# A change to a kernel

A Trainium2 kernel in raw Bass. Each change is traced through the code before it is run; then its result is given, and at the end why.

## The inputs

From the reference program:

~~~python
kernel_name = 'mk_adaln_d1_jaxref_r8_24d72a'
~~~

The reference program's inputs, by name, type and shape:

~~~text
L0_attn_x: float32 [8, 512, 128]
L0_attn_Wqkv: float32 [128, 384]
L0_attn_bqkv: float32 [384]
L0_attn_Wout: float32 [128, 128]
L0_attn_bout: float32 [128]
L0_attn_omega: float32 [2, 16, 8, 32]
L0_attn_quad_nodes: float32 [2]
L0_attn_quad_weights: float32 [2]
L0_ffn_positions: int32 [128]
L0_ffn_theta: float32 [32]
L0_ffn_gamma1: float32 [128]
L0_ffn_gamma2: float32 [128]
L0_ffn_q_w: float32 [128, 1024]
L0_ffn_q_b: float32 [1024]
L0_ffn_k_w: float32 [128, 1024]
L0_ffn_k_b: float32 [1024]
L0_ffn_v_w: float32 [128, 1024]
L0_ffn_v_b: float32 [1024]
L0_ffn_o_w: float32 [1024, 128]
L0_ffn_o_b: float32 [128]
L0_ffn_router_w: float32 [128, 31]
L0_ffn_router_b: float32 [31]
L0_ffn_sh_w1: float32 [128, 128]
L0_ffn_sh_b1: float32 [128]
L0_ffn_sh_w2: float32 [128, 128]
L0_ffn_sh_b2: float32 [128]
L0_ffn_re_w1: float32 [31, 128, 128]
L0_ffn_re_b1: float32 [31, 128]
L0_ffn_re_w2: float32 [31, 128, 128]
L0_ffn_re_b2: float32 [31, 128]
L0_c: float32 [8, 128]
L0_wmod: float32 [128, 768]
~~~

## The kernel

This version passes the check below. Parts that the changes do not touch are left out, as marked.

~~~python
from contextlib import ExitStack
from itertools import count as count_from
import numpy as np
import concourse.bass as bass
from concourse import mybir
F32 = mybir.dt.float32
BF16 = mybir.dt.bfloat16
U32 = mybir.dt.uint32
I32 = mybir.dt.int32
F32R = mybir.dt.float32r
ALU = mybir.AluOpType
ACT = mybir.ActivationFunctionType
AX = mybir.AxisListType.X
P = 128
D = 128
NB, SEQ = 8, 512
TB = SEQ // P
NT = NB * TB
# ... lines 19 to 22 left out
HALF = 2
HP = APAIR // HALF
# ... lines 25 to 29 left out
CLIP = 20.0
EXP_LOW = float(np.exp(-CLIP))
SETS = NB * HALF
AUNITS = SETS * TB
NR = NE - 1
ROWS = NT * P
STEP = 4
# ... lines 37 to 41 left out
WROW = 2 * P + 1
RING = 4
USED = (ROWS * TOPK + NR * (P - 1)) // P
assert USED <= TILES and X_ROWS >= NR * ROWS + P
BIG = 1e30
C_ID, C_MASKA, C_MASKB, C_IOTA, C_EIOTA, C_KEEP, C_SIGN, C_END = np.cumsum(
# ... lines 48 to 54 stand in the diff
TWO_PI = (_HI, _MID, float(np.float32(2 * np.pi - _HI - _MID)))
PI_UNDER = 3.1415925
def one(t, i):
    return t[:, bass.ds(i, 1), :].squeeze(1)
def wait_apart(eng, sem, value):
    eng.wait_ge(sem, value)
    eng.nop(nofuse=True)
def build_block(nc, a, out):
    ctx = ExitStack()
    with ctx:
        def sb(name, shape, dt=F32, where=ctx):
            return where.enter_context(nc.sbuf_tensor(name, shape, dt))
        def sem(name):
            return ctx.enter_context(nc.semaphore(name))
        bank = [ctx.enter_context(nc.psum_tensor(f"bank{i}", [P, 512], F32)) for i in range(5)]
        pt_banks = ctx.enter_context(nc.psum_tensor("pt_banks", [P, 2, 512], F32))
        bank += [pt_banks[:, 0], pt_banks[:, 1], ctx.enter_context(nc.psum_tensor("bank7", [P, 512], F32))]
        x_all = sb("x_all", [P, NT, D])
        mod_store = sb("mod_store", [P, 6, NB, D])
        mod_all = mod_store[:].rearrange("p k b d -> p b k d")
        slab_q = sb("slab_q", [P, NT * P])
        slab_k = sb("slab_k", [P, NT * P])
        slab_v = sb("slab_v", [P, NT * D])
        slab_x = sb("slab_x", [P, NT * P])
        ao_all = sb("ao_all", [P, NT, D])
        const = sb("const", [P, C_END])
        rows = sb("rows", [P, R_END])
        cols = sb("cols", [P, K_END])
        sel_src = sb("sel_src", [3 * NE, NE])
        ident_bf = sb("ident_bf", [P, P], BF16)
# ... lines 85 to 94 left out
        ident = const[:, C_ID:C_ID + P]
        mask_a = const[:, C_MASKA:C_MASKA + P]
        mask_b = const[:, C_MASKB:C_MASKB + SEQ]
        root2s, neg_s, wfeat, eps_col = (small[:, i:i + 1] for i in range(4))
        top = small[:, 4:5]
        bias_qkv = cols[:, K_QKV:K_QKV + PAIR * 3].rearrange("p (a k) -> p a k", k=3)
        v_all = slab_v[:].rearrange("p (n d) -> p n d", d=D)
# ... lines 102 to 116 left out
        gate_banks = [const[:, C_IOTA + P:C_IOTA + 4 * P], rows[:, R_BQKV:R_BQKV + 4 * P]]
        gates = [w[:, b * P:(b + 1) * P].rearrange("p (t e) -> p t e", e=NE) for w, n in zip(gate_banks, (3, 4)) for b in range(n)]
        region, filled = const[:, C_KEEP:C_KEEP + NE], spot[:, 0:NE]
# ... lines 120 to 127 left out
        rope = sb("rope", [P, 2, SEQ], where=wab)
        wa = ExitStack()
        wa_qkv = sb("wa_qkv", [P, 3 * D], where=wa)
        wa_out = sb("wa_out", [P, D], where=wa)
        omega_bd = sb("omega_bd", [P, APAIR * P], where=wa)
        kf = sb("kf", [P, HALF, HP, SEQ], where=wa)
        bias_hl = sb("bias_hl", [64, 3 * D], where=wa)
# ... lines 135 to 142 stand in the diff
        ang, turns = angles[:, 0], angles[:, 1]
        v_one = sb("v_one", [P, TB, AH, 32], where=wa)
        c_t = sb("c_t", [P, NB], where=wa)
        c_e = sb("c_e", [P, NB], where=wa)
        sil = sb("sil", [P, NB], where=wa)
        stats = sb("stats", [P, NT, 6], where=wa)
        mv = sb("mv", [P, NT, 2], where=wa)
        std = sb("std", [P, NT], where=wa)
        ms = sb("ms", [P, TT], where=wa)
        spare = sb("spare", [P, 2 * P], where=wa)
        gabout = spare[:, 0:D]
        sq_qkn = sb("sq_qkn", [P, 2, TB, 2 * D], where=wa)
        sq, qkn = sq_qkn[:, 0], sq_qkn[:, 1]
# ... lines 156 to 162 left out
        att_t = [slab_k[:, b * SEQ:(b + 1) * SEQ] for b in range(NB)]
        gated = [slab_q[:, b * SEQ:(b + 1) * SEQ].rearrange("p (t d) -> p t d", t=TB) for b in range(NB)]
# ... lines 165 to 169 left out
        x_hl = sb("x_hl", [P, 2, 2, SEQ], where=wb)
        raw = slab_k[:, 0:4 * SEQ].rearrange("p (k q) -> p k q", k=4)
        q_rot = slab_k[:, 4 * SEQ:6 * SEQ].rearrange("p (j q) -> p j q", j=2)
        k_rot = slab_k[:, 6 * SEQ:8 * SEQ].rearrange("p (j q) -> p j q", j=2)
        q_hl = sb("q_hl", [P, 2, 2, SEQ], where=wb)
        k_hl = sb("k_hl", [P, 2, 2, SEQ], where=wb)
        part = slab_q[:, 0:4 * SEQ].rearrange("p (k q) -> p k q", k=4)
        mod4 = mod_store[:, 4].rearrange("p b d -> p (b d)")
        prob = [w.rearrange("p (h q) -> p h q", h=2) for w in (slab_q[:, 15 * P * 2:16 * P * 2], mod4[:, SEQ:2 * SEQ],
                                                               slab_q[:, 6 * SEQ:6 * SEQ + 3 * P * 2], slab_q[:, 4 * SEQ:6 * SEQ])]
# ... lines 180 to 183 left out
        ctx_t = sb("ctx_t", [P, PAIR, SEQ], where=wb)
        v_sb = mod_store[:, 0:4].rearrange("p k b d -> p (k b d)").rearrange("p (j t d) -> p j t d", j=2, t=TB)
        rb_sb = mod4[:, 0:SEQ]
# ... lines 187 to 192 left out
        gates_t = sb("gates_t", [NE, SEQ])
# ... lines 194 to 210 left out
        sh_sum = slab_q[:, 6 * SEQ:7 * SEQ].rearrange("p (t d) -> p t d", d=D)
        x_t = slab_k[:, 0:2 * SEQ].rearrange("p (j q) -> p j q", j=2)
        hid = slab_k[:, 2 * SEQ:4 * SEQ].rearrange("p (j q) -> p j q", j=2)
        sh_hid = slab_k[:, 4 * SEQ:5 * SEQ]
        sh_w = slab_v[:, RING * SEQ:RING * SEQ + 2 * P].rearrange("p (k d) -> p k d", k=2)
        picked = [picks[:, r] for r in range(RING // 2)] + [
            slab_x[:, r * TB * TOPK * D:(r + 1) * TB * TOPK * D].rearrange("p (t d) -> p t d", t=TB) for r in range(RING // 2)]
        y_sb = slab_v[:, 0:RING * SEQ].rearrange("p (r t d) -> p r t d", r=RING, d=D)
        ld_const, ld_mod, ld_x, ld_wa, ld_wb = (sem(n) for n in ("ld_const", "ld_mod", "ld_x", "ld_wa", "ld_wb"))
        su_exp, su_dve, su_mod_mm, su_mod_ev, su_sin, su_pool, su_modfix = (
            sem(n) for n in ("su_exp", "su_dve", "su_mod_mm", "su_mod_ev", "su_sin", "su_pool", "su_modfix"))
# ... lines 222 to 227 left out
        a1_dve, ln_var, ln_std, h_ready, hT_done, hT_ready, qkv_done, qkv_ready, ss_ready, nrm_ready, \
            qkn_ready, qknT_done, qknT_saved, x_plus, v_saved = (
                sem("a1_" + n) for n in ("dve", "ln_var", "ln_std", "h_ready", "hT_done", "hT_ready",
                                         "qkv_done", "qkv_ready", "ss_ready", "nrm_ready", "qkn_ready",
                                         "qknT_done", "qknT_saved", "x_plus", "v_saved"))
# ... lines 233 to 255 left out
        a3_dve, a3_var, a3_std, a3_ms, a3_rms, xn_ready, xnT_done, xnT_saved, ao_set = (
            sem("a3_" + n) for n in ("dve", "var", "std", "ms", "rms", "xn_ready", "xnT_done", "xnT_saved",
                                     "ao_set"))
        qk_link, sq_ready, bias_link = (sem("a1_qk_link"), sem("a1_sq_ready"), sem("a1_bias_link"))
        N_STATS, N_ROOT, N_FIRST, N_SECOND, N_SQUARE, N_SCALE, N_TURN, N_BIAS = 9, 10, 11, 12, 13, 21, 22, 23
        def norm_at(n, first):
            b, r = divmod(n - first, HALF * TB)
            return b if r == 0 and 0 <= b < NB and n < AUNITS else None
        def norm_left(first):
            return [b for b in range(NB) if b * HALF * TB + first >= AUNITS]
# ... lines 266 to 285 left out
        def batch_at(u, first):
            b, r = divmod(u - first, PAIR)
            return b if r == 0 and 0 <= b < NB and u < UNITS else None
        def left_at_end(first):
            return [b for b in range(NB) if b * PAIR + first >= UNITS]
# ... lines 291 to 303 left out
        two_added, out_link, out_ready = (sem("c_" + n) for n in ("two_added", "out_link", "out_ready"))
        y_out = sem("c_stored")
        x_dram = a["x"].rearrange("b (t p) d -> p (b t) d", p=P)
        out_dram = out.rearrange("b (t p) d -> p (b t) d", p=P)
        @block.sync
# ... lines 309 to 321 stand in the diff
            sp.dma_start(wo[:], a["wo"]).then_inc(ld_wb, 16)
            sp.dma_start(wr[:], a["wr"]).then_inc(ld_wb, 16)
            sp.dma_start(b2[:], a["b2"]).then_inc(ld_wb, 16)
            sp.wait_ge(ld_wb, 48)
            sp.wait_ge(zeroed, 1)
# ... lines 327 to 330 left out
            for k, w in enumerate((a["w1"], a["w2"])):
                sp.dma_start(w_rows[:, :, k * P:(k + 1) * P].rearrange("e p d -> p e d"),
                             w.rearrange("p (e d) -> p e d", e=NE)).then_inc(w_laid, 16)
            sp.dma_start(w_rows[:, :, 2 * P:WROW].rearrange("e p o -> p (e o)"), cols[:, K_B1:K_B1 + NE],
                         allow_slow_non_contiguous=True).then_inc(w_laid, 16)
            sp.wait_ge(v_set, NT)
# ... lines 337 to 367 left out
            for k, w in enumerate((a["w1"], a["w2"])):
# ... lines 369 to 373 left out
            def fetch_half(i, t):
                row = sp.snap(sp_rows[t], min_val=0, max_val=NR * ROWS)
                sp.dma_start(w_in[:, i % RING, t, :], w_rows[bass.ds(row // ROWS, 1)].squeeze(0)).then_inc(tile_in[i % RING], 16)
# ... lines 377 to 380 left out
            for i in range(STEPS):
# ... lines 382 to 390 left out
                for t in range(tiles_in(i)):
                    row = sp.snap(sp_rows[t], min_val=0, max_val=NR * ROWS)
                    sp.dma_start(x_in[:, r, t, :], x_rows[bass.ds(row, P), :]).then_inc(tile_in[r], 16)
# ... lines 394 to 400 left out
            for b in range(NB):
                sp.wait_ge(out_ready, b + 1)
                sp.dma_start(out_dram[:, b * TB:(b + 1) * TB, :], x_all[:, b * TB:(b + 1) * TB, :]).then_inc(y_out, 16)
# ... lines 404 to 407 left out
        def _(pool):
            nc.gpsimd.memset(slab_x[:, 0:ZERO_ROWS * ROW], 0.0).then_inc(zeroed, 1)
            nc.gpsimd.memset(state[:], 0.0)
            nc.gpsimd.memset(v_one[:], 0.0).then_inc(su_pool, 1)
            pool.wait_ge(su_pool, 1)
            nc.gpsimd.memset(v_one[:, :, :, AHD:AHD + 1], 1.0).then_inc(su_pool, 1)
            nc.gpsimd.memset(eps_col, 1e-5).then_inc(su_pool, 1)
# ... lines 415 to 430 stand in the diff
            def output_bias(b):
                pool.wait_ge(xnT_done, b + 1)
                ab = ao_all[:, b * TB:(b + 1) * TB, :]
                nc.gpsimd.tensor_tensor(ab, ab, rows[:, R_OB:R_OB + D].unsqueeze(1).to_broadcast([P, TB, D]), ALU.add).then_inc(ao_set, 1)
            def clip_below(f, c):
                s, is_q = divmod(f, 2)
                pool.wait_ge(exp_done, f * HP + c + 1)
                if is_q:
                    nc.gpsimd.tensor_scalar(qf[:, s % HALF, c], qf[:, s % HALF, c], EXP_LOW, wfeat, ALU.max, ALU.mult).then_inc(qw_ready, 1)
                else:
                    nc.gpsimd.tensor_scalar(kf[:, s % HALF, c], kf[:, s % HALF, c], EXP_LOW, None, ALU.max).then_inc(kf_ready, 1)
            pool.wait_ge(v_saved, NB)
            pool.wait_ge(su_dve, SU_STEPS)
# ... lines 444 to 457 left out
            nc.gpsimd.tensor_tensor(w_hl[:, 1, :, 0:2].bitcast(F32R), w_src[:, :, 0:2], w_hl[:, 0, :, 0:2], ALU.subtract)
# ... lines 459 to 462 left out
            def x_low(b):
                pool.wait_ge(x_hi, b + 1)
                nc.gpsimd.tensor_tensor(x_hl[:, b % 2, 1].bitcast(F32R), slab_x[:, b * SEQ:(b + 1) * SEQ], x_hl[:, b % 2, 0],
                                        ALU.subtract).then_inc(x_lo, 1)
# ... lines 467 to 472 left out
            def low_part(which, u):
                pool.wait_ge(qk_hi, u * 2 + (which + 1))
                hl = (q_hl, k_hl)[which][:, u % 2]
                nc.gpsimd.tensor_tensor(hl[:, 1].bitcast(F32R), (q_rot, k_rot)[which][:, u % 2, :], hl[:, 0],
                                        ALU.subtract).then_inc(qk_lo, 1)
            def send(b, k):
# ... lines 479 to 485 left out
                for t in range(TB):
                    at = t * TOPK + k
                    nc.gpsimd.indirect_dma_start(x_rows, bass.IndirectOffsetOnAxis(dest[:, b % 2, at:at + 1], 0),
# ... lines 489 to 514 left out
            for b in (NB - 2, NB - 1):
# ... lines 516 to 518 left out
                for n in range(TB * TOPK):
                    nc.gpsimd.indirect_dma_start(x_rows, bass.IndirectOffsetOnAxis(to[:, n:n + 1], 0),
                                                 rows_end[:, b % 2, n // TOPK, n % TOPK, :], None).then_inc(sent[b % 2], 16)
            add_an(NB - 1, rows_end[:, 1, :, 0, 0:D])
            for i in range(STEPS):
# ... lines 524 to 526 left out
                for t in range(tiles_in(i)):
                    nc.gpsimd.indirect_dma_start(y_rows, bass.IndirectOffsetOnAxis(slot_id[:, r, t:t + 1].bitcast(U32), 0),
                                                 y_sb[:, r, t, :], None).then_inc(y_gone[r], 16)
            for b in range(NB):
                pool.wait_ge(picked_in[b % RING], 16 * (b // RING + 1))
                y3 = picked[b % RING]
# ... lines 533 to 538 stand in the diff
                b, half = divmod(n, 2)
                act.wait_ge(su_mod_mm, n + 1)
# ... lines 541 to 551 stand in the diff
            def save_h(g):
# ... lines 553 to 582 stand in the diff
                    act.wait_ge(h2_ready, b)
                nc.scalar.activation(std[:, 0:TB], mv[:, 0:TB, 1], ACT.Sqrt, bias=eps_col).then_inc(a3_std, 1)
            def norm_squares(b):
                act.wait_ge(h2_ready, b + 1)
                if b == 0:
                    act.wait_ge(x_clear, 80)
                if b >= 2:
                    act.wait_ge(xn_ready, b - 1)
                for t in range(TB):
                    at = b % 2 * TB + t
                    m = nc.scalar.activation(slab_x[:, (b * TB + t) * P:(b * TB + t + 1) * P], ao_all[:, b * TB + t, :], ACT.Square,
                                             accum_out=ms[:, at:at + 1])
                m.then_inc(a3_ms, 1)
            def rms_root(b):
                act.wait_ge(a3_ms, b + 1)
                m = ms[:, b % 2 * TB:(b % 2 + 1) * TB]
                nc.scalar.activation(m, m, ACT.Sqrt, bias=eps_col, scale=1.0 / D).then_inc(a3_rms, 1)
            def save_xn(b, turned):
                act.wait_ge(xnT_done, b + 1)
                nc.scalar.activation(slab_x[:, b * SEQ:(b + 1) * SEQ], turned[:], ACT.Copy).then_inc(xnT_saved, 1)
            def feature_exp(f, c):
                s, is_q = divmod(f, 2)
                act.wait_ge(min_done, f * HP + c + 1)
                e = (kf, qf)[is_q][:, s % HALF, c]
                nc.scalar.activation(e, e, ACT.Exp, bias=neg_s).then_inc(exp_done, 1)
            def save_kT(n):
# ... lines 609 to 611 left out
                nc.scalar.activation(kf_tok[:, n % 2].rearrange("p a b -> p (a b)"), bank[4][:],
                                     ACT.Copy).then_inc(kT_ready, 1)
            def save_o(n):
# ... lines 615 to 617 left out
                nc.scalar.activation(o_t, o_bank, ACT.Copy).then_inc(oT_ready, 1)
            def save_att(b):
                act.wait_ge(attT_done, b + 1)
                nc.scalar.activation(att_t[b], bank[4][:], ACT.Copy).then_inc(attT_ready, 1)
            act.wait_ge(su_dve, SU_STEPS)
            act.wait_ge(su_sin, 3)
            act.wait_ge(v_saved, NB)
# ... lines 625 to 652 left out
            nc.scalar.activation(w_src[:, :, 0, :], w_src[:, :, 0, :], ACT.Copy, scale=-0.125).then_inc(w_split, 1)
# ... lines 654 to 656 left out
            nc.scalar.activation(w_hl[:, 0].bitcast(F32R), w_src, ACT.Copy).then_inc(w_split, 1)
# ... lines 658 to 663 left out
            def x_high(b):
# ... lines 665 to 667 left out
                nc.scalar.activation(x_hl[:, b % 2, 0].bitcast(F32R), slab_x[:, b * SEQ:(b + 1) * SEQ], ACT.Copy).then_inc(x_hi, 1)
# ... lines 669 to 676 left out
            def save_pt(u, t):
                act.wait_ge(pT_done, 8 * u + 2 * t + 2)
                nc.scalar.activation(pt[:, :, 0:t + 1, t * P:(t + 1) * P],
                                     pt_banks[:, :, 0:(t + 1) * P].rearrange("p h (k q) -> p h k q", q=P),
                                     ACT.Copy).then_inc(pT_ready, 1)
# ... lines 682 to 687 left out
            def t_square(b, t, squared):
# ... lines 689 to 696 left out
                nc.scalar.activation(squared[:, t], ao_all[:, b * TB + t, :], ACT.Square, accum_out=t_ms[:, t:t + 1]).then_inc(t_msd, 1)
            def t_root(b):
                act.wait_ge(t_msd, (b + 1) * TB)
                nc.scalar.activation(t_ms[:], t_ms[:], ACT.Sqrt, bias=eps_col, scale=1.0 / D).then_inc(t_rms, 1)
# ... lines 701 to 704 left out
            def save_an(b):
                act.wait_ge(x_lo, b + 1)
                act.wait_ge(anT_done, b + 1)
                nc.scalar.activation(an_t[:, b, :], bank[int(b == NB - 1)][:], ACT.Copy).then_inc(anT_ready, 1)
# ... lines 709 to 748 left out
            def copy_rows(b, first, an):
                act.wait_ge(an_ready, b + 1)
                nc.scalar.activation(rows_end[:, b % 2, :, first:TOPK, 0:D], an.unsqueeze(2).to_broadcast([P, TB, TOPK - first, D]),
                                     ACT.Copy).then_inc(copied3, 1)
# ... lines 753 to 765 left out
            def shared_hidden(b):
# ... lines 767 to 769 left out
                nc.scalar.activation(gates_t[:], bank[7][0:NE, :], ACT.Copy).then_inc(gT_ready, 1)
                act.wait_ge(sh_up, b + 1)
                nc.scalar.activation(sh_hid, bank[6][:], ACT.Gelu, bias=cols[:, K_B1 + NR:K_B1 + NE]).then_inc(sh_act, 1)
            act_rows = [ctx.enter_context(act.register(f"act_row{t}")) for t in range(STEP // 2)]
            def fetch_w(i):
# ... lines 775 to 777 left out
                for t in range(STEP // 2, tiles_in(i)):
                    row = act.snap(act_rows[t - STEP // 2], min_val=0, max_val=NR * ROWS)
                    act.dma_start(w_in[:, i % RING, t, :], w_rows[bass.ds(row // ROWS, 1)].squeeze(0)).then_inc(tile_in[i % RING], 16)
# ... lines 781 to 797 left out
        def _(pe):
            def mm(o, l, r, start=True, stop=True, **kw):
                return nc.tensor.matmul(o, l, r, start=start, stop=stop, **kw)
            pe.wait_ge(su_dve, 3)
# ... lines 802 to 809 left out
            def turn_h(g):
                pe.wait_ge(h_ready, g + 1)
                for t in range(TB):
                    m = nc.tensor.transpose(bank[0][:, t * P:(t + 1) * P], hrow[:, t, :], ident)
                m.then_inc(hT_done, 1)
            def make_qkv(g):
                pe.wait_ge(hT_ready, g + 1)
                for t in range(TB):
                    out = bank[1 + t][:, 0:3 * D]
                    mm(out, thirty2nds[:].bitcast(F32R), bias_hl[:].bitcast(F32R), stop=False)
                    mm(out, h_t[:, t * P:(t + 1) * P], wa_qkv[:], start=False).then_inc(qkv_done, 1)
            def turn_qk(g):
                pe.wait_ge(qkn_ready, g + 1)
                for n in range(2):
                    for t in range(TB):
                        m = nc.tensor.transpose(bank[5 + n][:, t * P:(t + 1) * P], qkn[:, t, n * D:(n + 1) * D], ident)
# ... lines 826 to 837 stand in the diff
                if f:
                    pe.wait_ge(min_done, f * HP)
                for c in range(HP):
                    rs = slice(32 * c, 32 * c + 32)
                    p = HALF * c + s % HALF
                    mm(bank[c][:], omega_bd[rs, p * P:(p + 1) * P],
                       (slab_k, slab_q)[is_q][rs, s // HALF * SEQ:(s // HALF + 1) * SEQ]).then_inc(feat_done, 1)
            def turn_k(n):
# ... lines 846 to 857 left out
                for c in range(HP):
                    m = nc.tensor.transpose(bank[4][:, c * P:(c + 1) * P], kf[:, j, c, t * P:(t + 1) * P], ident)
                m.then_inc(kT_done, 1)
            def products(n):
# ... lines 862 to 867 left out
                for c in range(HP):
                    for par in range(2):
                        rs = slice(64 * par, 64 * par + 64)
                        m = mm(bank[5 + par][:, c * P:(c + 1) * P], kf[rs, j, c, t * P:(t + 1) * P], qf[rs, j, c, t * P:(t + 1) * P])
# ... lines 872 to 907 left out
            def turn_o(n):
                pe.wait_ge(oT_ready, n + 1)
                for slot in range(2):
                    m = nc.tensor.transpose(o_bank[:, slot * P:(slot + 1) * P], o_t[:, slot * P:(slot + 1) * P], ident)
                m.then_inc(o2_done, 1)
            def turn_att(b):
# ... lines 914 to 916 left out
                for t in range(TB):
                    m = nc.tensor.transpose(bank[4][:, t * P:(t + 1) * P], att[:, t], ident)
# ... lines 919 to 925 left out
            def turn_xn(b, to):
                pe.wait_ge(xn_ready, b + 1)
                for t in range(TB):
                    m = nc.tensor.transpose(to[:, t * P:(t + 1) * P], ao_all[:, b * TB + t, :], ident)
# ... lines 930 to 934 left out
            pe.wait_ge(qknT_saved, 2 * NB)
# ... lines 936 to 965 left out
            def project_qk(n, u):
# ... lines 967 to 978 left out
                for k, (wp, xp) in enumerate(((0, 0), (1, 0), (0, 1))):
# ... lines 980 to 1024 left out
            def turn_inverse(u):
                pe.wait_ge(p_inv, u + 1)
                pe.wait_ge(v_ready, min(u + TB, UNITS))
                nc.tensor.transpose(bank[2][0:2 * TB, 0:P], rinv[:, u % 2].rearrange("p t h -> p (t h)"), ident).then_inc(inv_done, 1)
# ... lines 1029 to 1050 left out
            def turn_an(b, to, an=None):
# ... lines 1052 to 1054 left out
                for t in range(TB):
                    m = nc.tensor.transpose(to[:, t * P:(t + 1) * P], t_rows[:, b % 2, t, 0:D] if an is None else an[:, t], ident)
# ... lines 1057 to 1062 left out
            def ranks(b, to):
                pe.wait_ge(t_set, 1)
                pe.wait_ge(chosen_ready, b + 1)
                flat = chosen.rearrange("p t e -> p (t e)")
                for s in range(TB):
                    mm(to[:, s * NE:TB * NE], before_bf if s == 0 else ones_bf, flat[:, 0:(TB - s) * NE],
                       start=s == 0, stop=False, skip_group_check=True)
                for s in range(TB):
                    m = mm(to[:, TB * NE:(TB + 1) * NE], ones_bf, flat[:, s * NE:(s + 1) * NE],
                           start=False, stop=s == TB - 1, skip_group_check=True)
                m.then_inc(rank_done, 1)
            def routing(u):
                for first, work_on in ((T_TURN, turn_an), (T_LOGIT, logits), (T_RANK, ranks)):
                    b = batch_at(u, first)
# ... lines 1077 to 1131 left out
            for k in range(2):
                m = mm(bank[6 + k][:, 0:TILES], of_tile[:, k:k + 1].to_broadcast([P, P]), ident)
# ... lines 1134 to 1136 left out
            def shared_up(b):
                if b:
                    pe.wait_ge(sh_link, b * 2)
                for t in range(TB):
                    m = nc.tensor.transpose(bank[7][0:NE, t * P:(t + 1) * P], gates[b][:, t, :], ident)
# ... lines 1142 to 1155 left out
            def turn_x(i):
# ... lines 1157 to 1161 left out
                for t in range(tiles_in(i)):
                    m = nc.tensor.transpose(bank[i % 2][:, t * P:(t + 1) * P], x_in[:, i % RING, t, 0:D], ident)
# ... lines 1164 to 1192 left out
        def _(dve):
            v = nc.vector
            def link(ins, s, at):
                ins.then_inc(s, 1)
                dve.wait_ge(s, at)
            dve.wait_ge(ld_mod, 32)
            dve.wait_ge(su_exp, 1)
# ... lines 1200 to 1231 stand in the diff
                m.then_inc(chain, 1)
                wait_apart(dve, chain, at)
# ... lines 1234 to 1295 stand in the diff
            v.tensor_tensor(rows[:, R_OB:R_OB + D], rows[:, R_OB:R_OB + D], bank[7][:, 3 * P:4 * P], ALU.add)
            dve.wait_ge(v_saved, NB)
            dve.wait_ge(su_sin, 3)
            def clip_above(f, c):
                s, is_q = divmod(f, 2)
                dve.wait_ge(feat_done, f * HP + HP)
                v.tensor_scalar((kf, qf)[is_q][:, s % HALF, c], bank[c][:], root2s, top, ALU.mult, ALU.min).then_inc(min_done, 1)
            def residual(b):
                dve.wait_ge(wo_done, b + 1)
                link(v.tensor_tensor(gated[b], bank[4][:].rearrange("p (t d) -> p t d", t=TB),
                                     mod_all[:, b:b + 1, 2, :].to_broadcast([P, TB, D]), ALU.mult), x1_link, b + 1)
                xb = x_all[:, b * TB:(b + 1) * TB, :]
# ... lines 1308 to 1335 left out
            in_norm = count_from(1)
            def statistics(b):
                dve.wait_ge(x1_done, b + 1)
                for t in range(TB):
                    m = v.bn_stats(stats[:, t, :], x_all[:, b * TB + t, :])
                m.then_inc(a3_dve, 1)
                wait_apart(dve, a3_dve, next(in_norm))
                for t in range(TB):
                    m = v.bn_aggr(mv[:, t, :], stats[:, t, :])
                m.then_inc(a3_var, 1)
            def norm_first(b):
                dve.wait_ge(a3_std, b + 1)
                link(v.reciprocal(std[:, 0:TB], std[:, 0:TB]), a3_dve, next(in_norm))
                for t in range(TB):
                    m = v.scalar_tensor_tensor(ao_all[:, b * TB + t, :], x_all[:, b * TB + t, :], mv[:, t, 0:1], mod_all[:, b, 4, :],
                                               ALU.subtract, ALU.mult)
                link(m, a3_dve, next(in_norm))
            def norm_second(b):
                for t in range(TB):
                    m = v.scalar_tensor_tensor(ao_all[:, b * TB + t, :], ao_all[:, b * TB + t, :], std[:, t:t + 1], mod_all[:, b, 3, :],
                                               ALU.mult, ALU.add)
                m.then_inc(h2_ready, 1)
            def norm_scale(b):
                dve.wait_ge(a3_rms, b + 1)
                m4 = ms[:, b % 2 * TB:(b % 2 + 1) * TB]
                link(v.reciprocal(m4, m4), a3_dve, next(in_norm))
                for t in range(TB):
                    m = v.scalar_tensor_tensor(ao_all[:, b * TB + t, :], ao_all[:, b * TB + t, :], m4[:, t:t + 1], rows[:, R_G1:R_G1 + D],
# ... lines 1364 to 1368 left out
            for n in range(AUNITS):
# ... lines 1370 to 1385 left out
                for first, work_on in ((N_STATS, statistics), (N_FIRST, norm_first), (N_SECOND, norm_second), (N_SCALE, norm_scale)):
                    if norm_at(n, first) is not None:
                        work_on(norm_at(n, first))
# ... lines 1389 to 1394 left out
            v.tensor_tensor(w_hl[:, 1, :, 2].bitcast(F32R), w_src[:, :, 2], w_hl[:, 0, :, 2], ALU.subtract)
# ... lines 1396 to 1398 left out
            def rotate(which, u):
# ... lines 1400 to 1403 left out
                v.tensor_tensor(part[:, k, :], raw[:, k, :], rope[:], ALU.mult).then_inc(
# ... lines 1405 to 1409 left out
            def minimum(u, t):
                for h in range(2):
# ... lines 1412 to 1415 left out
                    v.tensor_tensor_reduce(out=prob[t][:, h, :], in0=bank[3 + h][:, score_cols(t)], in1=mask_b[:, SEQ - n:SEQ],
# ... lines 1417 to 1446 left out
            def routing_constants():
# ... lines 1448 to 1451 left out
                v.tensor_tensor(before_bf, mask_a, ident, ALU.subtract).then_inc(t_set, 1)
# ... lines 1453 to 1467 left out
            def logit_bias(b, at):
# ... lines 1469 to 1472 left out
                v.tensor_tensor(logit, logit, red[:].unsqueeze(2).to_broadcast([P, TB, NR]), ALU.subtract).then_inc(lg_ready, 1)
# ... lines 1474 to 1663 left out
def kernel(**inputs):
# ... lines 1665 to 1668 left out
    def every(row, n=P):
# ... lines 1670 to 1672 left out
    rows = np.zeros((P, R_END), np.float32)
# ... lines 1674 to 1676 left out
    cols = np.zeros((P, K_END), np.float32)
# ... lines 1678 to 1706 left out
~~~

## The check

Each version is built for the chip and then run in the instruction-level simulator with its race detector on. The run must end, and the outputs must be finite and agree with the reference within bounds. A version can fail by a data race, a semaphore race, a deadlock, NaN or inf, wrong values, a read of memory that it has not written, or a refusal by the build. The simulator fills memory that was never written with NaN and refuses most reads of bytes that still belong to an earlier tile.

## Change 1, to the kernel above

~~~diff
--- before.py
+++ after.py
@@ -48,7 +48,7 @@
     [0, P, P, SEQ, SEQ, NE, NT, 1]).tolist()
 R_BQKV, R_BOUT, R_G1, R_G2, R_OB, R_RB, R_END = np.cumsum([0, 3 * D, D, D, D, D, NE]).tolist()
 K_NODE, K_WEIGHT, K_THETA, K_QKV, K_B1, K_END = np.cumsum([0, 1, 1, 1, PAIR * 3, NE]).tolist()
-SU_COS, SU_NODE, SU_MOD, SU_STEPS = 18, 19, 22, 34
+SU_NODE, SU_COS, SU_STEPS = 4, 27, 34
 ROUND = 12582912.0
 _HI = 6.28125
 _MID = float(np.uint32(int(np.float32(2 * np.pi - _HI).view(np.uint32)) & 0xFFFFF000).view(np.float32))
@@ -135,8 +135,9 @@
         thirty2nds = sb("thirty2nds", [64, P], where=wa)
         work = sb("work", [P, HALF * HP * SEQ], where=wa)
         qf = work[:].rearrange("p (j c q) -> p j c q", j=HALF, c=HP)
-        qkv = work[:, 0:12 * D].rearrange("p (t d) -> p t d", t=TB)
-        hrow = work[:, 12 * D:20 * D].rearrange("p (t d) -> p t d", d=D)
+        qkv = [w.rearrange("p (t d) -> p t d", t=TB)
+               for w in (work[:, 0:12 * D], kf[:].rearrange("p j c q -> p (j c q)")[:, 8 * D:20 * D])]
+        hrow = work[:, 12 * D:16 * D].rearrange("p (t d) -> p t d", d=D)
         h_t = work[:, 20 * D:24 * D]
         wmod = work[:, 24 * D:30 * D]
         angles = sb("angles", [P, 2, SEQ], where=wa)
@@ -309,13 +310,11 @@
         def _(sp):
             sp.dma_start(c_t[:], a["c_t"]).then_inc(ld_mod, 16)
             sp.dma_start(wmod, a["wmod"]).then_inc(ld_mod, 16)
+            sp.dma_start(x_all[:, 0:NT // 2, :], x_dram[:, 0:NT // 2, :]).then_inc(ld_x, 16)
+            sp.dma_start(cols[:], a["cols"]).then_inc(ld_const, 16)
             sp.dma_start(const[:], a["const"]).then_inc(ld_const, 16)
             sp.dma_start(rows[:], a["rows"]).then_inc(ld_const, 16)
-            sp.dma_start(cols[:], a["cols"]).then_inc(ld_const, 16)
             sp.dma_start(sel_src[:], a["sel"]).then_inc(ld_const, 16)
-            for h in range(2):
-                sp.dma_start(x_all[:, h * NT // 2:(h + 1) * NT // 2, :],
-                             x_dram[:, h * NT // 2:(h + 1) * NT // 2, :]).then_inc(ld_x, 16)
             sp.dma_start(wa_qkv[:], a["wa_qkv"]).then_inc(ld_wa, 16)
             sp.dma_start(wa_out[:], a["wa_out"]).then_inc(ld_wa, 16)
             sp.dma_start(omega_bd[:], a["omega_bd"]).then_inc(ld_wa, 16)
@@ -415,16 +414,15 @@
             pool.wait_ge(ld_x, 32)
             pool.wait_ge(ld_const, 64)
             pool.wait_ge(su_modfix, 1)
-            with pool.Fori(0, NB) as g:
+            for g in range(NB):
                 pool.wait_ge(h_ready, g + 1)
-                ga = mod_all[:, bass.ds(g, 1), 2, :].squeeze(1)
-                nc.gpsimd.tensor_tensor(gabout, ga, rows[:, R_BOUT:R_BOUT + D], ALU.mult).then_inc(x_plus, 1)
+                nc.gpsimd.tensor_tensor(gabout, mod_all[:, g, 2, :], rows[:, R_BOUT:R_BOUT + D], ALU.mult).then_inc(x_plus, 1)
                 pool.wait_ge(x_plus, g * 2 + 1)
-                xg = x_all[:, bass.ds(g * TB, TB), :]
+                xg = x_all[:, g * TB:(g + 1) * TB, :]
                 nc.gpsimd.tensor_tensor(xg, xg, gabout.unsqueeze(1).to_broadcast([P, TB, D]), ALU.add).then_inc(x_plus, 1)
                 pool.wait_ge(x_plus, g * 2 + 2)
                 pool.wait_ge(qkv_ready, g + 1)
-                nc.gpsimd.tensor_copy(v_all[:, bass.ds(g * TB, TB), :], qkv[:, :, 2 * D:3 * D]).then_inc(v_saved, 1)
+                nc.gpsimd.tensor_copy(v_all[:, g * TB:(g + 1) * TB, :], qkv[g % 2][:, :, 2 * D:3 * D]).then_inc(v_saved, 1)
             def set_v(i):
                 vt = v_all[:, i].rearrange("p (h d) -> p h d", h=AH)
                 nc.gpsimd.tensor_copy(v_one[:, i % TB, :, 0:AHD], vt).then_inc(v_set, 1)
@@ -533,6 +531,7 @@
                 nc.gpsimd.tensor_tensor(y3[:, :, 0:D], y3[:, :, 0:D], y3[:, :, D:2 * D], ALU.add).then_inc(two_added, 1)
         @block.scalar
         def _(act):
+            nc.scalar.dma_start(x_all[:, NT // 2:NT, :], x_dram[:, NT // 2:NT, :]).then_inc(ld_x, 16)
             act.wait_ge(ld_mod, 32)
             nc.scalar.activation(c_e[:], c_t[:], ACT.Exp, scale=-1.0).then_inc(su_exp, 1)
             for n in range(2 * NB):
@@ -541,11 +540,9 @@
                 nc.scalar.activation(mod_all[:, b, 3 * half:3 * half + 3, :],
                                      bank[n % 8][:, 0:3 * D].rearrange("p (k d) -> p k d", k=3),
                                      ACT.Copy).then_inc(su_mod_ev, 1)
-            act.wait_ge(su_dve, SU_COS)
-            nc.scalar.activation(rope[:, 0, :], rope[:, 0, :], ACT.Sin).then_inc(su_sin, 1)
-            nc.scalar.activation(rope[:, 1, :], rope[:, 1, :], ACT.Sin).then_inc(su_sin, 1)
-            act.wait_ge(su_dve, SU_NODE)
-            nc.scalar.activation(root2s, root2s, ACT.Sqrt).then_inc(su_sin, 1)
+                if n == NB:
+                    act.wait_ge(su_dve, SU_NODE)
+                    nc.scalar.activation(root2s, root2s, ACT.Sqrt).then_inc(su_sin, 1)
             act.wait_ge(su_pool, 3)
             act.wait_ge(ln_var, 1)
             nc.scalar.activation(std[:], mv[:, :, 1], ACT.Sqrt, bias=eps_col).then_inc(ln_std, 1)
@@ -553,30 +550,36 @@
                 act.wait_ge(hT_done, g + 1)
                 nc.scalar.activation(h_t, bank[0][:], ACT.Copy).then_inc(hT_ready, 1)
             def save_qkv(g):
+                if g >= 2:
+                    act.wait_ge(qkn_ready, g - 1)
+                    act.wait_ge(v_saved, g - 1)
                 for t in range(TB):
                     act.wait_ge(qkv_done, g * TB + (t + 1))
-                    m = nc.scalar.activation(qkv[:, t, :], bank[1 + t][:, 0:3 * D], ACT.Copy)
+                    m = nc.scalar.activation(qkv[g % 2][:, t, :], bank[1 + t][:, 0:3 * D], ACT.Copy)
                 m.then_inc(qkv_ready, 1)
+            def squares(g):
                 act.wait_ge(qkv_ready, g + 1)
-                nc.scalar.activation(sq, qkv[:, :, 0:2 * D], ACT.Square).then_inc(sq_ready, 1)
+                nc.scalar.activation(sq, qkv[g % 2][:, :, 0:2 * D], ACT.Square).then_inc(sq_ready, 1)
             def norms(g):
                 act.wait_ge(ss_ready, g + 1)
                 nc.scalar.activation(ss, ss, ACT.Sqrt).then_inc(nrm_ready, 1)
             def save_qk(g):
                 for n, slab in enumerate((slab_q, slab_k)):
                     act.wait_ge(qknT_done, g * 2 + (n + 1))
-                    nc.scalar.activation(slab[:, bass.ds(g * SEQ, SEQ)], bank[5 + n][:], ACT.Copy).then_inc(qknT_saved, 1)
+                    nc.scalar.activation(slab[:, g * SEQ:(g + 1) * SEQ], bank[5 + n][:], ACT.Copy).then_inc(qknT_saved, 1)
             save_h(0)
-            save_qkv(0)
-            with act.Fori(0, NB - 1) as g:
-                save_h(g + 1)
+            for g in range(NB):
+                save_qkv(g)
+                if g + 1 < NB:
+                    save_h(g + 1)
+                squares(g)
+                if g:
+                    save_qk(g - 1)
                 norms(g)
-                act.wait_ge(qkn_ready, g + 1)
-                act.wait_ge(v_saved, g + 1)
-                save_qkv(g + 1)
-                save_qk(g)
-            norms(NB - 1)
             save_qk(NB - 1)
+            act.wait_ge(su_dve, SU_COS)
+            nc.scalar.activation(rope[:, 0, :], rope[:, 0, :], ACT.Sin).then_inc(su_sin, 1)
+            nc.scalar.activation(rope[:, 1, :], rope[:, 1, :], ACT.Sin).then_inc(su_sin, 1)
             def deviation(b):
                 act.wait_ge(a3_var, b + 1)
                 if b:
@@ -826,12 +829,14 @@
                     m.then_inc(qknT_done, 1)
             turn_h(0)
             pe.wait_ge(bias_link, 2)
-            make_qkv(0)
-            with pe.Fori(0, NB - 1) as g:
-                turn_h(g + 1)
-                pe.wait_ge(qkv_ready, g + 1)
-                make_qkv(g + 1)
-                turn_qk(g)
+            for g in range(NB):
+                if g:
+                    pe.wait_ge(qkv_ready, g)
+                make_qkv(g)
+                if g + 1 < NB:
+                    turn_h(g + 1)
+                if g:
+                    turn_qk(g - 1)
             turn_qk(NB - 1)
             def features(f):
                 s, is_q = divmod(f, 2)
@@ -1200,32 +1205,6 @@
             link(v.tensor_scalar(c_e[:], c_e[:], 1.0, None, ALU.add), su_dve, 1)
             link(v.reciprocal(c_e[:], c_e[:]), su_dve, 2)
             link(v.tensor_tensor(sil[:], c_t[:], c_e[:], ALU.mult), su_dve, 3)
-            dve.wait_ge(ld_const, 64)
-            link(v.tensor_scalar(ang, const[:, C_IOTA:C_IOTA + SEQ], cols[:, K_THETA:K_THETA + 1], None, ALU.mult), su_dve, 4)
-            n = 4
-            for k, quarter in ((0, 0.25), (1, 0.0)):
-                r = rope[:, k, :]
-                for src, s1, s2, o0, o1 in ((ang, 1 / (2 * np.pi), quarter, ALU.mult, ALU.add),
-                                            (turns, ROUND, ROUND, ALU.add, ALU.subtract)):
-                    n += 1
-                    link(v.tensor_scalar(turns, src, float(s1), float(s2), o0, o1), su_dve, n)
-                for w, part_2pi in enumerate(TWO_PI):
-                    n += 1
-                    link(v.scalar_tensor_tensor(r, turns, -part_2pi, ang if w == 0 else r, ALU.mult, ALU.add), su_dve, n)
-                n += 1
-                link(v.tensor_scalar(r, r, float(2 * np.pi * quarter), PI_UNDER, ALU.add, ALU.min), su_dve, n)
-                n += 1
-                link(v.tensor_scalar(r, r, -PI_UNDER, None, ALU.max), su_dve, n)
-            assert n == SU_COS
-            link(v.tensor_scalar(root2s, cols[:, K_NODE:K_NODE + 1], 0.0, 2.0, ALU.max, ALU.mult), su_dve, SU_NODE)
-            link(v.tensor_scalar(neg_s, cols[:, K_NODE:K_NODE + 1], -1.0, None, ALU.mult), su_dve, SU_NODE + 1)
-            link(v.tensor_scalar(wfeat, cols[:, K_WEIGHT:K_WEIGHT + 1], 0.0, 1.0 / 32, ALU.max, ALU.mult), su_dve, SU_NODE + 2)
-            link(v.tensor_scalar(top, cols[:, K_NODE:K_NODE + 1], CLIP, None, ALU.add), su_dve, SU_NODE + 3)
-            v.tensor_copy(ident_bf[:], ident)
-            brow = rows[0:64, R_BQKV:R_BQKV + 3 * D]
-            link(v.tensor_copy(bias_hl[:].bitcast(F32R), brow), bias_link, 1)
-            v.tensor_tensor(bias_hl[32:64, :].bitcast(F32R), brow[32:64], bias_hl[32:64, :], ALU.subtract)
-            v.tensor_scalar(thirty2nds[:].bitcast(F32R), brow[:, 0:P], 0.0, 1.0 / 32, ALU.mult, ALU.add).then_inc(bias_link, 1)
             def moments(first, tiles, chain, at, var):
                 for t in range(tiles):
                     m = v.bn_stats(stats[:, t, :], x_all[:, t, :] if first is None else one(x_all, first + t))
@@ -1234,62 +1213,87 @@
                 for t in range(tiles):
                     m = v.bn_aggr(mv[:, t, :], stats[:, t, :])
                 m.then_inc(var, 1)
+            dve.wait_ge(ld_const, 64)
+            link(v.tensor_scalar(root2s, cols[:, K_NODE:K_NODE + 1], 0.0, 2.0, ALU.max, ALU.mult), su_dve, SU_NODE)
             dve.wait_ge(ld_x, 32)
             moments(None, NT, a1_dve, 1, ln_var)
+            brow = rows[0:64, R_BQKV:R_BQKV + 3 * D]
+            link(v.tensor_copy(bias_hl[:].bitcast(F32R), brow), bias_link, 1)
+            v.tensor_tensor(bias_hl[32:64, :].bitcast(F32R), brow[32:64], bias_hl[32:64, :], ALU.subtract)
+            v.tensor_scalar(thirty2nds[:].bitcast(F32R), brow[:, 0:P], 0.0, 1.0 / 32, ALU.mult, ALU.add).then_inc(bias_link, 1)
             dve.wait_ge(su_mod_ev, 2 * NB)
             v.tensor_scalar(mod_all[:, :, 1, :], mod_all[:, :, 1, :], 1.0, None, ALU.add)
             link(v.tensor_scalar(mod_all[:, :, 4, :], mod_all[:, :, 4, :], 1.0, None, ALU.add), bias_link, 3)
             def normalise(g, batches, mean, rstd, chain, count, shift, scale1):
                 tiles = batches * TB
                 def row(t, k):
-                    return mod_all[:, bass.ds(g * batches + t // TB, 1), k, :].squeeze(1)
+                    return mod_all[:, g * batches + t // TB, k, :]
                 for t in range(tiles):
-                    m = v.scalar_tensor_tensor(hrow[:, t, :], one(x_all, g * tiles + t), mean(t), row(t, scale1), ALU.subtract, ALU.mult)
+                    m = v.scalar_tensor_tensor(hrow[:, t, :], x_all[:, g * tiles + t, :], mean(t), row(t, scale1), ALU.subtract, ALU.mult)
                 link(m, chain, count)
                 for t in range(tiles):
                     m = v.scalar_tensor_tensor(hrow[:, t, :], hrow[:, t, :], rstd(t), row(t, shift), ALU.mult, ALU.add)
                 return m
             def make_h(g):
-                flat = mv[:].rearrange("p t k -> p (t k)")
-                normalise(g, 1, lambda t: flat[:, bass.ds(g * (2 * TB) + 2 * t, 1)],
-                          lambda t: std[:, bass.ds(g * TB + t, 1)], a1_dve, g + 3, 0, 1).then_inc(h_ready, 1)
-            qk = qkv[:, :, 0:2 * D]
+                if g:
+                    dve.wait_ge(hT_done, g)
+                normalise(g, 1, lambda t: mv[:, g * TB + t, 0:1],
+                          lambda t: std[:, g * TB + t:g * TB + t + 1], a1_dve, g + 3, 0, 1).then_inc(h_ready, 1)
             def squares(g):
                 dve.wait_ge(sq_ready, g + 1)
                 link(v.tensor_reduce(ss, sq.rearrange("p t (h d) -> p t h d", d=AHD), AX, ALU.add), qk_link, g * 2 + 1)
                 v.tensor_scalar(ss, ss, 1e-24, None, ALU.max).then_inc(ss_ready, 1)
-            def unit_qk(g, first=False):
+            def unit_qk(g):
+                qk = qkv[g % 2][:, :, 0:2 * D]
                 dve.wait_ge(nrm_ready, g + 1)
                 link(v.reciprocal(ss, ss), qk_link, g * 2 + 2)
-                if not first:
+                if g:
                     dve.wait_ge(qknT_done, g * 2)
                 v.tensor_tensor(qkn.rearrange("p t (h d) -> p t h d", d=AHD), qk.rearrange("p t (h d) -> p t h d", d=AHD),
                                 ss.unsqueeze(3).to_broadcast([P, TB, 2 * AH, AHD]), ALU.mult).then_inc(qkn_ready, 1)
                 dve.wait_ge(qkn_ready, g + 1)
-            def batch(g, first=False):
-                dve.wait_ge(hT_done, g + 1)
-                make_h(g + 1)
-                squares(g)
-                unit_qk(g, first)
             dve.wait_ge(ln_std, 1)
             link(v.reciprocal(std[:], std[:]), a1_dve, 2)
             make_h(0)
             sg = kf[:, 0, 0:2].rearrange("p c q -> p (c q)").rearrange("p (b d) -> p b d", d=D)
             mg = angles[:].rearrange("p j q -> p (j q)").rearrange("p (b d) -> p b d", d=D)
-            for w, k in enumerate((2, 5)):
+            setup = count_from(SU_NODE + 1)
+            def set_up(ins):
+                link(ins, su_dve, next(setup))
+            def away_from_zero(k):
                 g = mod_all[:, :, k, :]
-                link(v.tensor_scalar(sg, g, 0.0, 2.0, ALU.is_ge, ALU.mult), su_dve, SU_MOD + 5 * w + 1)
-                link(v.tensor_scalar(sg, sg, 1.0, None, ALU.subtract), su_dve, SU_MOD + 5 * w + 2)
-                link(v.scalar_tensor_tensor(mg, g, -1.0, g, ALU.mult, ALU.max), su_dve, SU_MOD + 5 * w + 3)
-                link(v.tensor_scalar(mg, mg, 0.25, None, ALU.max), su_dve, SU_MOD + 5 * w + 4)
-                link(v.tensor_tensor(g, mg, sg, ALU.mult), su_dve, SU_MOD + 5 * w + 5)
+                set_up(v.tensor_scalar(sg, g, 0.0, 2.0, ALU.is_ge, ALU.mult))
+                set_up(v.tensor_scalar(sg, sg, 1.0, None, ALU.subtract))
+                set_up(v.scalar_tensor_tensor(mg, g, -1.0, g, ALU.mult, ALU.max))
+                set_up(v.tensor_scalar(mg, mg, 0.25, None, ALU.max))
+                set_up(v.tensor_tensor(g, mg, sg, ALU.mult))
+            def phase(k, quarter):
+                r = rope[:, k, :]
+                for src, s1, s2, o0, o1 in ((ang, 1 / (2 * np.pi), quarter, ALU.mult, ALU.add),
+                                            (turns, ROUND, ROUND, ALU.add, ALU.subtract)):
+                    set_up(v.tensor_scalar(turns, src, float(s1), float(s2), o0, o1))
+                for w, part_2pi in enumerate(TWO_PI):
+                    set_up(v.scalar_tensor_tensor(r, turns, -part_2pi, ang if w == 0 else r, ALU.mult, ALU.add))
+                set_up(v.tensor_scalar(r, r, float(2 * np.pi * quarter), PI_UNDER, ALU.add, ALU.min))
+                set_up(v.tensor_scalar(r, r, -PI_UNDER, None, ALU.max))
+            away_from_zero(2)
             v.engine_nop().then_inc(su_modfix, 1)
-            batch(0, True)
-            with dve.Fori(1, NB - 1) as g:
-                batch(g)
-            squares(NB - 1)
-            unit_qk(NB - 1)
-            dve.wait_ge(su_sin, 2)
+            make_h(1)
+            set_up(v.tensor_scalar(neg_s, cols[:, K_NODE:K_NODE + 1], -1.0, None, ALU.mult))
+            set_up(v.tensor_scalar(wfeat, cols[:, K_WEIGHT:K_WEIGHT + 1], 0.0, 1.0 / 32, ALU.max, ALU.mult))
+            set_up(v.tensor_scalar(top, cols[:, K_NODE:K_NODE + 1], CLIP, None, ALU.add))
+            v.tensor_copy(ident_bf[:], ident)
+            set_up(v.tensor_scalar(ang, const[:, C_IOTA:C_IOTA + SEQ], cols[:, K_THETA:K_THETA + 1], None, ALU.mult))
+            phase(0, 0.25)
+            for g in range(NB):
+                squares(g)
+                unit_qk(g)
+                if g + 2 < NB:
+                    make_h(g + 2)
+            phase(1, 0.0)
+            assert next(setup) == SU_COS + 1
+            away_from_zero(5)
+            dve.wait_ge(su_sin, 3)
             link(v.tensor_scalar(rope[:, 1, :], rope[:, 1, :], const[:, C_SIGN:C_SIGN + 1], None, ALU.mult), su_dve, SU_STEPS - 1)
             link(v.tensor_scalar(bias_qkv[:, :, 0], bias_qkv[:, :, 0], -0.125, None, ALU.mult), su_dve, SU_STEPS)
             dve.wait_ge(ob_done, 1)
~~~

### Trace

**Step 1. Hunks in order.**
- Constants: `SU_NODE, SU_COS, SU_STEPS = 4, 27, 34`; `SU_MOD` goes.
- Buffers: `qkv` becomes two views, one in `work`, one in `kf`; `hrow` shrinks from 8D to 4D.
- Sync: DMA order changes; `x_all` second half leaves this queue.
- Pool: unrolled loop, `qkv[g % 2]`.
- Scalar: issues the second `x_all` load; the `root2s` root moves inside the modulation loop; `Sin` moves to the end; the batch loop is reordered around `save_qkv`, `save_h`, `squares`, `save_qk`, `norms`.
- PE: unrolled, `make_qkv(g)`, `turn_h(g+1)`, `turn_qk(g-1)`.
- Vector, first part: rope and column set-up removed, `root2s` and bias split kept near `moments`.
- Vector, second part: a `setup` counter, `away_from_zero`, `phase`, interleaved `make_h`, new tail.

**Step 2. Buffer extents.** D = 128 and SEQ = 512. `kf` holds HALF*HP*SEQ floats; `rs = slice(32 * c, ...)` and bank[4] filled by HP blocks of P point to HP = 4, so 4096 floats. The second `qkv` takes 8D..20D = 1024..2560, 12D = 1536 floats, which divides into TB = 4 rows of 3D. `sg` is `kf[:, 0, 0:2]`, floats 0..1024. The two meet at 1024 without overlap. In `work`: qkv[0] 0..1536, hrow 1536..2048, h_t 2560..3072, wmod 3072..3840. All disjoint.

**Step 3. Loads.** Could `ld_x` be met early by two queues? Both printed readers wait for 32, the full total of two DMAs of 16, so both have landed. `ld_const` still totals 64 from four DMAs and is awaited at 64. The order of issue therefore does not matter.

**Step 4. The qkv slots on Scalar.** g = 0 writes slot 0, g = 1 slot 1, g = 2 slot 0 again. Before it, `act.wait_ge(qkn_ready, 1)` and `act.wait_ge(v_saved, 1)` cover both readers of batch 0. For g = 7 the waits are 6 and 6, covering batch 5. The Square of g-2 has finished, since `qkn_ready` g-1 descends from it through `sq_ready`. `sq` is rewritten by `squares(g)` after `norms(g-1)` waited `ss_ready` g, which follows the Vector reduction.

**Step 5. PE banks.** `make_qkv(g)` waits `qkv_ready` g, so banks 1..4 are drained. `turn_h(g+1)` rewrites bank[0]; `make_qkv(g)` had waited `hT_ready` g+1, the end of its read. `save_h(g+1)` rewrites `h_t` after `save_qkv(g)` waited for all four `qkv_done`. `turn_qk(g-1)` rewrites banks 5 and 6: `save_qk(g-2)` stands before `norms(g-1)` in Scalar's FIFO, whose `nrm_ready` leads to `qkn_ready` g, which PE awaits. Ordered.

**Step 6. hrow with one slot of four tiles.** `make_h(g)` waits `hT_done` g, the transposes of the previous batch. `make_h(1)` needs `turn_h(0)`, which depends only on `make_h(0)` and earlier work. Its chain values are 3 for g = 0, 4 for g = 1, up to 10 for g = 7, after a1_dve 1 and 2. They agree with one increment per batch.

**Step 7. Early cross waits.** Scalar at n = NB waits su_dve 4. Vector reaches its fourth increment after `ld_const` 64, with nothing from Scalar beyond `su_exp`. No cycle. Pool's `gabout` reads gate 2 after `su_modfix`, which follows `away_from_zero(2)`; its x update follows `h_ready` g+1. Nothing hazardous there.

**Step 8. The su_dve count, by hand.** `count_from` is `itertools.count`. Increments 1, 2, 3 are c_e, c_e, sil; `root2s` is 4. `setup = count_from(SU_NODE + 1)` starts at 5.
- `away_from_zero(2)`: five links, 5..9.
- neg_s 10, wfeat 11, top 12. `ident_bf` does not count. ang 13.
- `phase(0, 0.25)`: 2 + 3 + 1 + 1 = 7 links, 14..20.
- `phase(1, 0.0)`: 21..27.

Semaphore and wait agree at 27, and Scalar's `act.wait_ge(su_dve, SU_COS)` is met.

**Step 9. What does the assertion do to the counter?** The line is `assert next(setup) == SU_COS + 1`. `next(setup)` returns 28, equal to 28, so the build goes on. But the call has taken 28 from the iterator. The next call, inside the first `set_up` of `away_from_zero(5)`, returns 29. That instruction is `v.tensor_scalar(sg, g, 0.0, 2.0, ...)` with `link(ins, su_dve, 29)`: `ins.then_inc(s, 1)` raises su_dve from 27 to 28, then `dve.wait_ge(s, 29)`.

**Step 10. Can anything else give the missing increment?** Every printed su_dve increment is on Vector, through `link`. The old numbering leaves no gap either: 4 + 14 = 18, then 19..22, then SU_MOD + 1..10 = 23..32, then 33 and 34. The new one has real increments 28..32 for the five gate steps, then `SU_STEPS - 1` = 33 and `SU_STEPS` = 34, again with no spare. So the total is right only without the skip; the intermediate waits ask 29..33 where 28..32 exist. The next increment lies behind the wait on the same engine. Vector stays there for ever.

**Step 11. Consequences.** Vector never issues the rest of `away_from_zero(5)`, nor the step to 34. Scalar finishes its Sin instructions and then waits `su_dve, SU_STEPS`; Pool waits the same value. PE's features need Vector's `min_done`. Nothing drains to the output.

**Step 12. Anything met earlier?** `mg` in `angles` is used by gate 2 before `ang` is written, linked in order. `phase(1)` reads `ang` intact, since nothing between writes `angles`. The final `sg` would overwrite kf 0..1024, which qkv[1] does not cover. The new operands are SBUF tensors of forms already in use: static slices in place of register ones. No race or refusal shows in the printed lines before the stall.

**Step 13. Weighing.** The consumed counter value is certain on every schedule: su_dve stands at 28 while Vector waits for 29. The slot reuse in steps 4 to 6 is closed by its waits. The forecast is a deadlock on the Vector queue right after the first instruction of `away_from_zero(5)`.

Verdict before the run: it deadlocks (chance of passing: 2 in 100).

### Result

The version deadlocked.

~~~text
DeadlockException: Deadlock detected!
simulate(): machine quiescent with 53 timeline(s) still parked — deadlock:
  core 0 I-19251: parked on SemWait { wait: SyncWait { sync_type: semaphore, id: 106, ant_name: Some("su_dve"), wait_mode: sem_ge_imm, wait_value: Some(29), wait_reg: None }, receive_overhead_ns: 7 }
  core 0 I-2788: parked on SemWait { wait: SyncWait { sync_type: semaphore, id: 106, ant_name: Some("su_dve"), wait_mode: sem_ge_imm, wait_value: Some(34), wait_reg: None }, receive_overhead_ns: 35 }
[cut]
~~~

## Trying a fix

Steps 9 and 10 found this: I-19251 is Vector's su_dve wait for 29, out of step since `assert next(setup) == SU_COS + 1` took 28; I-2788 waits for 34 behind it. The list is cut. The repair must keep that check and return 28 to `set_up`.

~~~diff
--- before.py
+++ after.py
@@ -1293,4 +1293,5 @@
             phase(1, 0.0)
             assert next(setup) == SU_COS + 1
+            setup = count_from(SU_COS + 1)
             away_from_zero(5)
             dve.wait_ge(su_sin, 3)
~~~

`set_up` looks `setup` up when it is called, so the fresh counter gives 28 to 32 to `away_from_zero(5)`, and the two closing links reach 33 and 34. The assertion stays in force. No buffer or instruction is added. The remaining risk is a fault after the stall: the reuse of `kf` and `work` by the feature stage, or something in the left-out lines. The printed waits order that reuse, so a pass is likely. Chance of passing: 90 in 100.

The patched version passed the check.

The run confirms that the build's count check holds and that all waits on `su_dve` are met in the simulator; the patched version was not run on a chip. The patch cures the fault: the gate steps wait for 28 to 32, and nothing of the change is given up. Another place to mend is the assertion itself, moved below `away_from_zero(5)` and compared with `SU_STEPS - 1`. The run did not test any hunk of the change alone.

## Why change 1 failed

The rule comes from the code: `count_from` gives an iterator, each `next` uses up one value, and `link` waits for whatever value it is handed, so every value drawn before one that `link` waits for needs its own increment; a value drawn after the last such wait does no harm. Before the change, `assert n == SU_COS` compared a plain integer and used up nothing, and the later waits were written as offsets from `SU_NODE` and `SU_MOD`, or in terms of `SU_STEPS`.

The unreachable wait is part of the program's own semaphore arithmetic, so a chip would hang too (not run). The Trainium skill's page on debugging hangs lists unsatisfiable semaphore waits as a usual cause.

The trace in hindsight. The forecast was right. Step 9 decided it, and step 10 closed the escape by finding no other printed increment. Recounted: 5 + 3 + 1 + 7 + 7 = 23 set-up links carry the count from 4 to 27, and five more plus two give 34. Step 12 gives one reason loosely: after `ang` is written, `phase(0, 0.25)` does write `turns`, which is `angles[:, 1]`, but `ang` is `angles[:, 0]` and stays intact. Step 11 is too broad about PE: in the printed lines `features(f)` waits for `min_done` only under `if f:`, so the first call does not need it; the stall is the same. Step 2 inferred HP = 4, because the line that sets `APAIR` is left out. The patched version's pass supports the closings of steps 4 to 6 in the simulator only.

To carry over. When hand-numbered semaphore waits are replaced by a shared counter, check every `next` on it, those inside assertions included, against a real increment, because a true assertion can still shift all later wait values.
